# A change to a kernel

A Trainium2 kernel in raw Bass. Each change is traced through the code before it is run; then its result is given, and at the end why.

## The inputs

From the reference program:

~~~python
kernel_name = 'mk_gnn_resnorm_d4_gnn_r16_836a42'
~~~

The reference program's inputs, by name, type and shape:

~~~text
x: float32 [6250, 128]
src: int32 [100000]
dst: int32 [100000]
edge_attr_10: float32 [100000, 10]
edge_attr_4: float32 [100000, 4]
node_vec1: float32 [6250, 1]
L0_gnn_W_sc0: float32 [32, 32]
L0_gnn_W_sc1: float32 [32, 32]
L0_gnn_W_l10: float32 [32, 32]
L0_gnn_W_l11: float32 [32, 32]
L0_gnn_W_l20: float32 [64, 32]
L0_gnn_W_l21: float32 [64, 32]
L0_gnn_W_fc1: float32 [10, 100]
L0_gnn_W_fc2: float32 [100, 128]
L1_gnn_W_msg: float32 [128, 128]
L1_gnn_b_msg: float32 [128]
L1_gnn_W_att: float32 [256, 1]
L1_gnn_b_att: float32 [1]
L1_gnn_W_ih: float32 [384, 128]
L1_gnn_b_ih: float32 [384]
L1_gnn_W_hh: float32 [384, 128]
L1_gnn_b_hh: float32 [384]
L1_gnn_gamma: float32 [128]
L1_gnn_beta: float32 [128]
L2_gnn_W0: float32 [128, 128]
L2_gnn_b0: float32 [128]
L2_gnn_cw0: float32 [4]
L2_gnn_cb0: float32 [1]
L2_gnn_a0: float32 [1]
L2_gnn_g0: float32 [128]
L2_gnn_be0: float32 [128]
L2_gnn_blank0: float32 [128]
L2_gnn_W1: float32 [128, 128]
L2_gnn_b1: float32 [128]
L2_gnn_cw1: float32 [4]
L2_gnn_cb1: float32 [1]
L2_gnn_a1: float32 [1]
L2_gnn_g1: float32 [128]
L2_gnn_be1: float32 [128]
L2_gnn_blank1: float32 [128]
L3_gnn_enc_W: float32 [128, 128]
L3_gnn_enc_b: float32 [128]
L3_gnn_Wl0: float32 [256, 128]
L3_gnn_bl0: float32 [256]
L3_gnn_Wr0: float32 [256, 128]
L3_gnn_Wl1: float32 [256, 256]
L3_gnn_bl1: float32 [256]
L3_gnn_Wr1: float32 [256, 256]
L3_gnn_Wl2: float32 [256, 256]
L3_gnn_bl2: float32 [256]
L3_gnn_Wr2: float32 [256, 256]
L3_gnn_Wl3: float32 [128, 256]
L3_gnn_bl3: float32 [128]
L3_gnn_Wr3: float32 [128, 256]
L3_gnn_g0: float32 [256]
L3_gnn_b0: float32 [256]
L3_gnn_g1: float32 [256]
L3_gnn_b1: float32 [256]
L3_gnn_g2: float32 [256]
L3_gnn_b2: float32 [256]
L3_gnn_dec_W: float32 [128, 128]
L3_gnn_dec_b: float32 [128]
~~~

## The kernel

This version passes the check below. Parts that the changes do not touch are left out, as marked.

~~~python
import itertools
import math
from contextlib import ExitStack
import concourse.bass as bass
from concourse import mybir
F32 = mybir.dt.float32
I32 = mybir.dt.int32
F16 = mybir.dt.float16
BF16 = mybir.dt.bfloat16
ALU = mybir.AluOpType
ACT = mybir.ActivationFunctionType
DVE_E = mybir.EngineType.DVE
# ... lines 13 to 15 left out
P = 128
N_NODES = 6250
N_EDGES = 100000
BLOCKS = -(-N_NODES // P)
NP = BLOCKS * P
GROUP_TILES = 4
RING = 4
GROUPS = 196
EDGE_TILES = -(-N_EDGES // P)
TILES = GROUPS * GROUP_TILES
ITERS = GROUPS // RING
WIN = 128
REGION = 6400
CHUNK = 448
# ... lines 30 to 32 left out
BASIS = 10
SLOTS = 4
# ... lines 35 to 69 left out
HOT_TILES, DENSE_TILES = 468, 576
HOT_GROUPS = HOT_TILES // GROUP_TILES
COLD_GROUPS = GROUPS - HOT_GROUPS
NEAR_NODES, LATE_FROM, LATE_TO = 2304, 2204, 3442
# ... lines 74 to 86 left out
SUPER_COLS = NEAR_NODES // SUPERS
STEPS = SUPERS * BLOCKS
GATE_STREAM = 4
PARTS = 3
SLOT_ROWS = 2 * SLOTS + 1
REACHES = [reach_of(group) for group in range(GROUPS)]
# ... lines 93 to 103 left out
BUILD_RINGS, LATE_RINGS = 5, 3
# ... lines 105 to 116 left out
    for share, (_, _, node, end_node, windows, runs) in enumerate(SHARES):
        last = runs[-1][0]
        before = list(itertools.accumulate((WIDTHS[w] - 1 for w in windows), initial=0))
# ... lines 120 to 126 left out
    total, done, found = sum(costs), 0, [[] for _ in range(groups)]
# ... lines 128 to 150 left out
    width = min(CHUNK, N_NODES - chunk * CHUNK) if isinstance(chunk, int) else CHUNK
# ... lines 152 to 169 left out
    def ps(self, name, shape):
        return self.stack.enter_context(self.nc.psum_tensor(f"{self.name}_{name}_ps", shape, F32))
    def sem(self, name):
        self.sems.append(self.nc.alloc_semaphore(f"{self.name}_{name}", self.first + len(self.sems)))
        return self.sems[-1]
# ... lines 175 to 185 left out
def cols(region, start, width):
    return region[:, bass.ds(start, width)]
# ... lines 188 to 213 left out
def first_table_phase(nc, X, table, rhs, row_scale, clear, weight_terms, edge_in, left, parts, terms, edges_loaded, split_stored):
    SUB = 7
# ... lines 216 to 308 left out
def split_table_phase(nc, name, sources, table, params, rhs, room, clear=()):
    K, TURNS = len(sources), 4
    width = rhs[0].shape[-1]
    SUB = 4
# ... lines 313 to 315 left out
    with Scope(nc, name) as s:
# ... lines 317 to 339 left out
        def _(act):
            def make_stage(i):
# ... lines 342 to 344 left out
                for k in range(K):
                    scale, shift = params[k]
                    ins = nc.scalar.activation(stage[:, i % 3, k, 0:n * P], sources[k][:, at:at + n * P], ACT.Relu,
                                               bias=shift, scale=scale)
# ... lines 349 to 394 left out
def norm_product_phase(nc, name, X, table, ident, eps, rhs, bias, plus=None, parts=None, rest=None, clear=(),
                       loads=None, room_free=()):
    SUB = 7
    W, count, width = SUB * P, BLOCKS // SUB, rhs.shape[-1]
    with Scope(nc, name) as s:
        stats, mv = s.sb("stats", [P, 2, SUB, 6]), s.sb("mv", [P, 2, SUB, 2])
        sd, rs, nm = s.sb("sd", [P, 2, SUB]), s.sb("rs", [P, 2, SUB]), s.sb("nm", [P, 2, SUB])
        rows = s.sb("rows", [P, 2, SUB, P])
        found = s.sb("found", [P, 2, SUB, width]) if parts is None else rest
# ... lines 404 to 444 left out
        def _(act):
# ... lines 446 to 451 left out
            def normalise(i):
# ... lines 453 to 456 left out
                for b in range(SUB):
                    ins = nc.scalar.activation(rows[:, c, b, :], turned[:, c, b * P:(b + 1) * P], ACT.Identity,
                                               bias=nm[:, c, b:b + 1], scale=rs[:, c, b:b + 1])
# ... lines 460 to 566 left out
        def _(sp):
            if loads is not None:
                loads.issue(sp)
            for i in range(count):
                c = i % 2
                into = table[i * W:(i + 1) * W, :].rearrange("(b p) f -> p b f", p=P)
# ... lines 573 to 580 left out
def norm_table_phase(nc, name, X, table, ident, eps, plus, normed_by=None, keep=True, loads=None, blank_row=None):
    SUB = 7
    W, count = SUB * P, BLOCKS // SUB
    with Scope(nc, name) as s:
        stage = s.sb("stage", [P, 2, W])
        stats, mv = s.sb("stats", [P, 2, SUB, 6]), s.sb("mv", [P, 2, SUB, 2])
# ... lines 587 to 608 left out
        def _(act):
            def scaled_addend(i):
                if i >= 2:
                    act.wait_ge(staged, i - 1)
                nc.scalar.activation(addend[:, i % 2, :], plus[:, i * W:(i + 1) * W], ACT.Identity, bias=normed_by[1],
                                     scale=normed_by[0]).then_inc(addend_made, 1)
# ... lines 615 to 617 left out
            def normalise(i):
# ... lines 619 to 624 left out
                for b in range(SUB):
                    ins = nc.scalar.activation(rows[:, c, b, :], turned[:, c, b * P:(b + 1) * P], ACT.Identity,
                                               bias=nm[:, c, b:b + 1], scale=rs[:, c, b:b + 1])
# ... lines 628 to 716 left out
def batchnorm_params_phase(nc, name, items, stats, eps):
    with Scope(nc, name) as s:
        K = len(items)
# ... lines 720 to 723 left out
        def _(dve):
            for k in range(K):
                nc.vector.bn_aggr(mv[:, k, :], stats[k]).then_inc(aggregated, 1)
            for k, (gamma, beta, scale, shift) in enumerate(items):
# ... lines 728 to 730 left out
                nc.vector.tensor_tensor(scale, rs[:, k:k + 1], gamma, ALU.mult).then_inc(step, 1)
                dve.wait_ge(step, 3 * k + 2)
                nc.vector.tensor_tensor(ms[:, k:k + 1], mv[:, k, 0:1], scale, ALU.mult).then_inc(step, 1)
# ... lines 734 to 736 left out
        def _(act):
            for k in range(K):
                act.wait_ge(aggregated, k + 1)
                nc.scalar.activation(sd[:, k:k + 1], mv[:, k, 1:2], ACT.Sqrt, bias=eps[:, 0:1]).then_inc(rooted, 1)
def add_normed_phase(nc, name, out, base, H, scale, shift):
    cuts = [0, NP // 2, NP]
    with Scope(nc, name) as s:
# ... lines 744 to 746 left out
        def _(act):
            for a, b in zip(cuts, cuts[1:]):
                nc.scalar.activation(H[:, a:b], H[:, a:b], ACT.Identity, bias=shift, scale=scale).then_inc(normed, 1)
# ... lines 750 to 754 left out
def added_table_phase(nc, name, base, H, scale, shift, into, table, ident, loads, blank_row):
    SUB = 7
    W, count = SUB * P, BLOCKS // SUB
    with Scope(nc, name) as s:
# ... lines 759 to 765 left out
        def _(act):
            for i in range(count):
                if i >= 2:
                    act.wait_ge(added, i - 1)
                nc.scalar.activation(addend[:, i % 2, :], H[:, i * W:(i + 1) * W], ACT.Identity, bias=shift,
                                     scale=scale).then_inc(addend_made, 1)
# ... lines 772 to 843 left out
        self.before = tiles(extra["dst_before"])
# ... lines 845 to 857 left out
def tensor_pass(nc, gathers, name, table, width, idx, rel, iota, bases, aggs, extra):
    A = 2
    with Scope(nc, name) as s:
# ... lines 861 to 863 left out
        gathered = gathers.sems
# ... lines 865 to 921 left out
        def _(act):
            def silu(q):
# ... lines 924 to 926 left out
                nc.scalar.activation(hidden[:, q % 2, :], hidden_ps[0:HID, :], ACT.Silu,
                                     scale=1.0 / math.sqrt(BASIS)).then_inc(hidden_made, 1)
            def weigh(q):
                act.wait_ge(weight_made, q + 1)
                for t in range(GROUP_TILES):
                    scaled = weight_ps[:, q % 2, t * P:(t + 1) * P].rearrange("p (c u) -> p c u", u=MUL)[:, 0:4:2, :]
                    ins = nc.scalar.activation(scaled, scaled, ACT.Copy,
                                               scale=cols(extra["edge_attr"], (q * GROUP_TILES + t) * 4, 1))
# ... lines 935 to 990 left out
        def _(dve):
            def add_up(q, r, start):
# ... lines 993 to 995 left out
                for a, region in enumerate(aggs):
                    into = cols(region, start, REACHES[q])
                    nc.vector.tensor_tensor(into, into, sums[:, r, a * WIN:a * WIN + REACHES[q]], ALU.add).then_inc(added, 1)
            def operands(i, h):
# ... lines 1000 to 1013 left out
                dve.wait_ge(gathered[h], gathers.count(h, GROUP_TILES * (i + 1)))
# ... lines 1015 to 1040 left out
def gate_pass(nc, gathers, name, table, idx, rel, iota_half, bases, dense, agg, extra):
    G, width = GROUP_TILES, P + 1
# ... lines 1043 to 1049 left out
    x, slot_sums, own = extra["x"], extra["slot_sums"], extra["own"]
    with Scope(nc, name) as s:
# ... lines 1052 to 1068 left out
        gathered = gathers.sems
# ... lines 1070 to 1077 left out
        own_summed, own_stored = s.sem("own_summed"), s.sem("own_stored")
# ... lines 1079 to 1091 left out
        def _(sp):
            for n in range(STEPS):
# ... lines 1094 to 1097 left out
                sp.dma_start(messages[:, k, :], table[b * P:(b + 1) * P, :]).then_inc(streamed[k], 16)
# ... lines 1099 to 1114 left out
        def _(act):
            def gates(n):
                k, b, u = n % GATE_STREAM, n % BLOCKS, n // BLOCKS
                if b == 0:
                    act.wait_ge(at_dense_summed, u + 1)
                    nc.scalar.activation(at_dense[:], gate_ps[:, 0:SUPER_COLS], ACT.Identity).then_inc(at_dense_kept, 1)
# ... lines 1121 to 1124 left out
                nc.scalar.activation(gates_of(n), at_dense[:], ACT.Sigmoid,
                                     bias=messages[:, k, P:width]).then_inc(gates_made, 1)
            def keep_own(i):
                act.wait_ge(own_summed, i + 1)
# ... lines 1129 to 1139 left out
            for j in range(COLD_GROUPS):
# ... lines 1141 to 1150 left out
                act.wait_ge(gathered[h], gathers.count(h, G * (j // RING) + tiles_of(HOT_GROUPS + j)))
# ... lines 1152 to 1158 left out
        def _(pe):
# ... lines 1160 to 1167 left out
            def own_products(i):
# ... lines 1169 to 1171 left out
                ins.then_inc(own_summed, 1)
# ... lines 1173 to 1221 left out
        def _(dve):
# ... lines 1223 to 1273 left out
            def add_up(j, start, hot_starts):
# ... lines 1275 to 1279 left out
                into = cols(agg, start, reach)
                nc.vector.tensor_tensor(into, into, sums[:, r, 0:reach], ALU.add).then_inc(added, 1)
                if j > 0:
                    dve.wait_ge(slots_added, slot_adds(j))
                into = slot_sums[0:SLOT_ROWS, bass.ds(start, reach)]
                nc.vector.tensor_tensor(into, into, sums[0:SLOT_ROWS, r, slots_at:slots_at + reach],
                                        ALU.add).then_inc(slots_added, 1)
                for c, (hot_start, g) in enumerate(zip(hot_starts, beside(j))):
                    dve.wait_ge(slots_added, slot_adds(j) + 1 + c)
                    into, at = slot_sums[0:SLOT_ROWS, bass.ds(hot_start, REACHES[g])], hot_slots_at[c]
                    nc.vector.tensor_tensor(into, into, sums[0:SLOT_ROWS, r, at:at + REACHES[g]],
                                            ALU.add).then_inc(slots_added, 1)
            def add_dense(u, groups):
# ... lines 1293 to 1297 left out
                into = agg[:, u * SUPER_COLS:(u + 1) * SUPER_COLS]
                nc.vector.tensor_tensor(into, into, kept if u < SUPERS - 1 else dense_ps[:, 0:SUPER_COLS], ALU.add).then_inc(dense_added, 1)
# ... lines 1300 to 1311 left out
            for j in range(COLD_GROUPS):
# ... lines 1313 to 1317 left out
                if j > 0:
                    if (j - 1) % RING == 0:
                        count = min(RING, COLD_GROUPS - j + 1)
                        starts = load_bases(DVE_E, bases, HOT_GROUPS + j, count)
                        hot_starts = load_bases(DVE_E, bases, PAIRED + j, count)
# ... lines 1323 to 1327 left out
            if last % RING == 0:
                starts = load_bases(DVE_E, bases, HOT_GROUPS + 1 + last, 1)
                hot_starts = load_bases(DVE_E, bases, PAIRED + 1 + last, 1)
            add_up(last, starts[last % RING], starts_beside(last))
            for u in range(SUPERS):
                if last_group[u] + 2 >= COLD_GROUPS:
                    add_dense(u, COLD_GROUPS)
            dve.wait_ge(slots_added, slot_adds(COLD_GROUPS))
# ... lines 1336 to 1342 stand in the diff
    most_cols = max(nodes for _, _, nodes, _ in supers)
    sage_cols, bank_cols = A * most_cols, -(-most_cols // 512) * 512
    steps = len(supers) * BLOCKS
    words = most_cols + PARTS * width
    stream = 4
    steps_in = spread_over([supers[n // BLOCKS][2] for n in range(steps)], cold_groups - 1) + [[]]
    own_in = [[i for i in range(BLOCKS) if 1 + i * (cold_groups - 2) // BLOCKS == j] for j in range(cold_groups)]
    last_group = [next(j for j in range(cold_groups) if BLOCKS * (u + 1) - 1 in steps_in[j]) for u in range(len(supers))]
    slot_tiles = [sum(tiles_of(hot_groups + j) for j in range(h, cold_groups, RING)) for h in range(RING)]
    fresh = own["outs"][0] is not aggs[0]
    stats_in = [[] for _ in range(cold_groups + 1)]
    for chunk in range(CHUNKS if stats is not None else 0):
        node, to = chunk * CHUNK, (chunk + 1) * CHUNK
        summed_by = next((j for j in range(cold_groups) if LEAST_NODES[hot_groups + j] >= to), cold_groups)
# ... lines 1357 to 1363 left out
    with Scope(nc, name) as s:
# ... lines 1365 to 1368 left out
        if A == 2:
            kept = room[:, ring_words:ring_words + sage_cols]
            rel_half = room[:, ring_words + sage_cols:ring_words + sage_cols + cold_groups * G // 2].bitcast(F16)
            z_at = ring_words + sage_cols + cold_groups * G // 2
            z_block = room[:, z_at:z_at + len(own["sources"]) * P].rearrange("p (k f) -> p k f", f=P)
            scaled_sums = s.sb("scaled_sums", [P, A, WIN])[:]
            assert z_at + len(own["sources"]) * P <= NP
        else:
            kept = s.sb("kept", [P, sage_cols])[:]
            rel_half = room[:, ring_words:ring_words + cold_groups * G // 2].bitcast(F16)
            small = room[:, REGION - (1 + len(own["sources"])) * P:]
            scaled_sums, z_block = (small[:, a * P:b * P].rearrange("p (k f) -> p k f", f=P)
                                    for a, b in ((0, 1), (1, 1 + len(own["sources"]))))
# ... lines 1382 to 1395 stand in the diff
        @block.sync
        def _(sp):
            for n in range(steps):
                k, b, u = n % stream, n % BLOCKS, n // BLOCKS
                if n == 1:
# ... lines 1401 to 1403 left out
                counts, first, nodes, _ = supers[u]
                sp.dma_start(counts_ring[:, k, 0:nodes], counts[b, :, first:first + nodes]).then_inc(streamed[k], 16)
                sp.dma_start(table_ring[:, k, most_cols:words], table[b * P:(b + 1) * P, :]).then_inc(streamed[k], 16)
# ... lines 1407 to 1409 left out
        def _(pool):
            for j in range(cold_groups):
# ... lines 1412 to 1414 left out
                for t in range(tiles_of(hot_groups + j)):
                    at = (hot_groups + j) * G + t
                    nc.gpsimd.indirect_dma_start(
                        rows[:, h, t, :], None, table, bass.IndirectOffsetOnAxis(ap=idx[:, at:at + 1], axis=0)
                    ).then_inc(gathered[h], 16)
        @block.scalar
        def _(act):
            def make_z(i):
                if i > 0:
# ... lines 1424 to 1457 stand in the diff
                if b == 0 and u > 0:
                    pe.wait_ge(dense_kept, u * A)
                pe.wait_ge(streamed[k], 32 * (n // stream + 1))
                nodes = supers[u][2]
                for a in range(A):
                    for part in range(PARTS):
                        from_table = most_cols + part * width + a * P
                        for at in range(0, nodes, 512):
                            to = min(at + 512, nodes)
                            ins = nc.tensor.matmul(dense_ps[:, a * bank_cols + at:a * bank_cols + to],
                                                   table_ring[:, k, from_table:from_table + P], counts_ring[:, k, at:to],
                                                   start=(b == 0 and part == 0), stop=(b == BLOCKS - 1 and part == PARTS - 1))
                ins.then_inc(stepped, 1)
            def decode_weights():
# ... lines 1472 to 1491 stand in the diff
                pe.wait_ge(gathered[h], gathers.count(h, G * (j // RING) + tiles_of(hot_groups + j)))
                reach = REACHES[hot_groups + j]
                for a in range(A):
                    for t in range(G):
                        for part in range(PARTS):
                            at = part * width + a * P
# ... lines 1498 to 1501 left out
        def _(dve):
            last_add = {}
            def load_bases(source, at, count):
# ... lines 1505 to 1519 left out
            def add_up(j, start):
# ... lines 1521 to 1525 left out
                for a in range(A):
                    ins = nc.vector.tensor_tensor(scaled_sums[:, a, 0:reach], sums[:, r, a * P:a * P + reach],
                                                  cols(inv_count, start, reach), ALU.mult)
                ins.then_inc(scaled, 1)
                dve.wait_ge(scaled, j + 1)
                for a in range(A):
                    into = cols(aggs[a], start, reach)
                    after_last_add(a)
                    nc.vector.tensor_tensor(into, into, scaled_sums[:, a, 0:reach], ALU.add).then_inc(added, 1)
                    last_add[a] = (added, j * A + a + 1)
            def add_own(i):
                dve.wait_ge(own_summed, i + 1)
                M = len(own["outs"])
# ... lines 1539 to 1548 stand in the diff
                        last_add[m] = (own_added, i + 1)
            def keep_dense(u):
                _, _, nodes, node = supers[u]
                if u > 0:
                    dve.wait_ge(dense_added, u * A)
                dve.wait_ge(stepped, (u + 1) * BLOCKS)
                for a in range(A):
                    at = a * most_cols
                    nc.vector.tensor_tensor(kept[:, at:at + nodes], dense_ps[:, a * bank_cols:a * bank_cols + nodes],
                                            inv_count[:, node:node + nodes], ALU.mult).then_inc(dense_kept, 1)
            def add_dense(u):
                _, _, nodes, node = supers[u]
                for a in range(A):
                    dve.wait_ge(dense_kept, u * A + a + 1)
                    after_last_add(a)
                    into = aggs[a][:, node:node + nodes]
                    nc.vector.tensor_tensor(into, into, kept[:, a * most_cols:a * most_cols + nodes],
                                            ALU.add).then_inc(dense_added, 1)
                    last_add[a] = (dense_added, u * A + a + 1)
            def count_up(j):
                for a in range(A if stats_in[j] else 0):
                    after_last_add(a)
                    for chunk in stats_in[j]:
                        chunk_stats(nc, stats[a], aggs[a], chunk)
            def keep_decoded():
                wl, wr, _, _, dec_b, out_b = decode
# ... lines 1575 to 1584 stand in the diff
                one_hots(j)
                if j > 0:
                    if (j - 1) % RING == 0:
                        starts = load_bases(bases, hot_groups + j, min(RING, cold_groups - j + 1))
                    add_up(j - 1, starts[(j - 1) % RING])
                    for i in own_in[j - 1]:
                        add_own(i)
                for u in range(len(supers)):
# ... lines 1593 to 1596 left out
            add_up(cold_groups - 1, load_bases(bases, GROUPS, 1)[0])
# ... lines 1598 to 1606 left out
        self.shift = sb("far_shift", [P, WINDOWS])
# ... lines 1608 to 1610 left out
        self.passes, self.gathers = 0, [0, 0]
def prep_phase(nc, rel, bases, offsets, key, low, hot_rel, src_idx, wide_iota, far, inputs, ident, loads, pieces, pieces_loaded,
               last_loads, rooms):
    with Scope(nc, "prep") as s:
# ... lines 1615 to 1636 left out
        def _(sp):
# ... lines 1638 to 1641 left out
            sp.dma_start(base_bc[:], inputs["bases"][0:1, 1:1 + GROUPS].broadcast_to([P, GROUPS])).then_inc(loaded, 16)
            sp.dma_start(bases[:], inputs["bases"]).then_inc(loaded, 16)
            sp.dma_start(base_cols[:].rearrange("p a k -> p (a k)"), inputs["base_cols"]).then_inc(loaded, 16)
            sp.dma_start(starts[:], inputs["win_start"]).then_inc(loaded, 16)
            sp.dma_start(hot_room, inputs["hot_room"].broadcast_to([P, DENSE_TILES])).then_inc(loaded, 16)
            sp.dma_start(hot_least, inputs["hot_least"].broadcast_to([P, DENSE_TILES])).then_inc(loaded, 16)
            sp.dma_start(hot_base, inputs["hot_base"].broadcast_to([P, DENSE_TILES])).then_inc(loaded, 16)
            sp.dma_start(hot_width, inputs["hot_width"].broadcast_to([P, DENSE_TILES])).then_inc(loaded, 16)
            sp.dma_start(reach_bc[:], inputs["reach"].broadcast_to([P, GROUPS])).then_inc(loaded, 16)
            sp.dma_start(before_bc[:], inputs["before_least"].broadcast_to([P, GROUPS])).then_inc(loaded, 16)
# ... lines 1652 to 1762 left out
def far_pass(nc, far, name, kind, table, width, hot_groups, src_dram, rel, iota, bases, aggs, extra, stats=None):
    tensor, gate, plain = kind == "tensor", kind == "gate", kind == "sum"
    A = 1 if gate else 2 if tensor else width // P
    T, dense_groups = GROUP_TILES, 0 if tensor else hot_groups
    turn = far.passes // 3
    far_gathered, before = far.gathered[turn], far.gathers[turn]
    with Scope(nc, name) as s:
        idx = s.sb("idx", [P, T], I32)
# ... lines 1771 to 1810 left out
        def _(sp):
            def body(w, g, _, missed):
                sp.wait_ge(done, w)
                sp.sem_inc(sp_tick, 1)
                sp.dma_start(idx[:], cols(src_dram, g * T, T)).then_inc(loaded, 16)
                if tensor:
                    sp.dma_start(edge_in[:], cols(extra["edge_in"], g * (T * P), T * P)).then_inc(loaded, 16)
# ... lines 1818 to 1829 left out
        def _(act):
            if tensor:
                def body(w, g, _, missed):
                    act.wait_ge(hidden_summed, w)
                    nc.scalar.activation(hidden[:], hidden_ps[0:HID, 0:T * P], ACT.Silu,
                                         scale=1.0 / math.sqrt(BASIS)).then_inc(hidden_made, 1)
                    act.wait_ge(far_gathered, w * (16 * T) + before)
                    for t in range(T):
                        ins = nc.scalar.activation(y_ea0[:, t, :], rows[:, t, :], ACT.Copy,
                                                   scale=cols(extra["edge_attr"], g * (T * 4) + t * 4, 1))
# ... lines 1840 to 1889 left out
        def _(dve):
# ... lines 1891 to 1895 left out
            def body(w, g, start, missed):
# ... lines 1897 to 1902 left out
                else:
                    nc.vector.tensor_scalar(past[:], r, float(WIN), None, ALU.is_ge)
                    nc.vector.tensor_scalar(moved[:], r, cols(far.shift, w, 1), None, ALU.add).then_inc(step, 1)
                dve.wait_ge(step, w * 2 - 1)
                nc.vector.tensor_tensor(match[:], iota[:].unsqueeze(1).broadcast_to(shape),
                                        moved[:].unsqueeze(2).broadcast_to(shape), ALU.is_equal).then_inc(step, 1)
# ... lines 1909 to 1948 left out
                for a, (ps, rws, region) in enumerate(targets):
                    into = region[0:rws, bass.ds(start, WIN)]
# ... lines 1951 to 1999 left out
def gru_phase(nc, X, agg, H, hidden_r, hidden_n, w, stats, slot_sums, slot_idx, inv_count, ident, room):
    W, count, C = 2 * CHUNK, CHUNKS // 2, SLOT_ROWS
    with Scope(nc, "gru") as s:
# ... lines 2003 to 2013 left out
        empty, source = (room[:, at:at + BLOCKS * SLOTS].rearrange("p (b c) -> p b c", c=SLOTS) for at in (empty_at, source_at))
# ... lines 2015 to 2044 left out
        def _(act):
            def body(i, c):
# ... lines 2047 to 2051 left out
                nc.scalar.activation(chunks(z[:, c, :]), sums(z_ps), ACT.Sigmoid, bias=w["b_z"]).then_inc(z_gated, 1)
                act.wait_ge(mixed, i + 1)
                nc.scalar.activation(n[:, c, :], pre_n[:, c, :], ACT.Tanh, bias=w["b_in"]).then_inc(tanhed, 1)
            looped_pairs(act, count, body)
        @block.gpsimd
        def _(pool):
            def body(i, c):
                pool.wait_ge(tanhed, i + 1)
                nc.gpsimd.tensor_tensor(d[:, c, :], cols(X, i * W, W), n[:, c, :], ALU.subtract).then_inc(d_made, 1)
# ... lines 2061 to 2064 left out
        def _(dve):
            def finish(i, c):
                dve.wait_ge(e_made, i + 1)
                nc.vector.tensor_tensor(cols(H, i * W, W), e[:, c, :], n[:, c, :], ALU.add).then_inc(done, 1)
# ... lines 2069 to 2072 left out
            def body(i, c):
# ... lines 2074 to 2079 left out
                nc.vector.tensor_tensor(rh[:, c, :], r[:, c, :], cols(hidden_n, i * W, W), ALU.mult).then_inc(weighed, 1)
# ... lines 2081 to 2101 left out
class BlankRow:
    def __init__(self, nc, s, loads, blank, w_T, b_row, same, table, ident):
        self.nc, self.loads, self.blank, self.w_T, self.b_row, self.table = nc, loads, blank, w_T, b_row, table
        self.ident, self.same = ident, same
        self.ps, self.row = s.ps("blank_ps", [1, 512]), s.sb("blank_row", [1, P])
        self.summed, self.added, self.stored = s.sem("blank_summed"), s.sem("blank_added"), s.sem("blank_stored")
    def product(self, pe):
        pe.wait_ge(self.loads.loaded, self.loads.total)
        self.nc.tensor.matmul(self.ps[:, 0:P], self.blank, self.w_T, start=True, stop=True).then_inc(self.summed, 1)
    def add_bias(self, dve):
# ... lines 2112 to 2114 left out
        self.nc.vector.tensor_tensor(self.row[:], self.ps[:, 0:P], self.b_row, ALU.add).then_inc(self.added, 1)
    def store(self, sp):
        sp.wait_ge(self.added, 1)
        sp.dma_start(self.table[N_NODES:N_NODES + 1, :], self.row[:]).then_inc(self.stored, 16)
# ... lines 2119 to 2121 left out
def store_last(sp, table, rows, at, stored):
# ... lines 2123 to 2125 left out
    sp.dma_start(table[at:last, :].rearrange("(b p) f -> p b f", p=P), rows[:, 0:full, :]).then_inc(stored, 16)
    for a, b in ((0, even), (even, N_NODES - last), (N_NODES + 1 - last, P)):
        sp.dma_start(table[last + a:last + b, :], rows[a:b, full, :]).then_inc(stored, 16)
class LateBuild:
    def __init__(self, nc, s, share, part, key, low, offsets, same, iota, dense, stages, stored, room=None):
        self.key_from, _, _, _, self.windows, self.runs = SHARES[share]
# ... lines 2132 to 2138 left out
        if room is None:
            ring = s.sb("hot_key", [P, LATE_RINGS, keys], BF16)
            room = s.sb("hot_low", [P, 2, GROUP_TILES, P], BF16), [ring[:, r, :] for r in range(LATE_RINGS)]
# ... lines 2142 to 2153 left out
        _, values = self.nc.values_load_multi_w_load_instructions(
            self.offsets[0:1, at:at + 1], engines=[engine], min_val=0, max_val=most,
            skip_runtime_bounds_check_because="a window begins within the one before it")
# ... lines 2157 to 2203 left out
    def evict(self, act, w):
# ... lines 2205 to 2211 left out
        if w == first and self.empties(q):
            half = self.columns(q) // 2
            self.nc.scalar.activation(self.stage_words(q).rearrange("p (b d) -> p b d", d=half),
                                      self.iota[:, 0:half].unsqueeze(1).broadcast_to([P, BLOCKS, half]),
                                      ACT.Copy, scale=0.0).then_inc(self.emptied, 1)
# ... lines 2217 to 2235 left out
def sort_phase(nc, gathers, name, X, H, table, slot_idx, w, ident, stats, spread, late, own):
    SUB, TURNED = 7, 3
    slot_uses = [len(range(b, BLOCKS, SUB)) for b in range(SUB)]
    with Scope(nc, name) as s:
        rows = s.sb("rows", [P, SUB, SLOTS, P])
        t1, t2, t3 = s.sb("t1", [P, SLOTS, P]), s.sb("t2", [P, 2, SLOTS, P]), s.sb("t3", [P, 2, P])
# ... lines 2242 to 2245 left out
        gathered = gathers.sems
# ... lines 2247 to 2268 left out
        def _(pe):
            def finish(n):
# ... lines 2271 to 2275 left out
                nc.tensor.matmul(turned[:, r, 0:P], own[:], X[:, n * P:(n + 1) * P], start=False, stop=True).then_inc(flipped, 1)
# ... lines 2277 to 2288 left out
        def _(act):
            def lowest(n):
# ... lines 2291 to 2293 left out
                nc.scalar.activation(least[:, n % 2, :], t2[:, n % 2, 0, :], ACT.Identity, bias=w["cb"],
                                     scale=w["cw"][:, 0:1]).then_inc(least_made, 1)
            def finish(n):
                act.wait_ge(flipped, n + 1)
                nc.scalar.activation(cols(H, n * P, P), turned[:, n % TURNED, 0:P], ACT.Copy).then_inc(done, 1)
# ... lines 2299 to 2312 left out
        def _(dve):
# ... lines 2314 to 2316 left out
            nc.vector.tensor_scalar(own[:], ident[:], w["a"], None, ALU.mult).then_inc(own_made, 1)
            for n in range(BLOCKS):
                b, c = n % SUB, n % 2
                turn = build.turns(n, BLOCKS)
                dve.wait_ge(gathered[b], gathers.count(b, SLOTS * (n // SUB + 1)))
# ... lines 2322 to 2336 left out
                nc.vector.tensor_tensor(t3[:, 1, :], t2[:, c, 1, :], t2[:, c, 2, :], ALU.max).then_inc(ticked, 1)
# ... lines 2338 to 2354 left out
def sage_phase(nc, name, means, wl, outs, stats):
    M, K = len(outs), len(means)
# ... lines 2357 to 2388 left out
def gnn_kernel(nc, inp, out):
    Scope.turn = Loads.count = 0
    gathers = Gathers(nc, 7)
    sbuf = ExitStack()
    with sbuf:
# ... lines 2394 to 2397 left out
        X, A, B, C, D, E = (sb(n, [P, REGION]) for n in ("x", "ra", "rb", "rc", "rd", "re"))
        rel = sb("rel", [P, TILES + GROUP_TILES])
        src_idx = sb("src_idx", [P, TILES], I32)
        bases = sb("bases", [1, GROUPS + 2], I32)
# ... lines 2402 to 2406 left out
        scale, shift = sb("scale", [P, 2]), sb("shift", [P, 2])
        stats = sb("stats", [P, BLOCKS * 6])
# ... lines 2409 to 2419 left out
        def far_edges(name, kind, table, width, hot_groups, aggs, stats=None, **extra):
# ... lines 2421 to 2424 left out
        room = D[:, room_at:room_at + GATE_STREAM * (P + 1)]
        assert room_at + GATE_STREAM * (P + 1) + 3 * GROUP_TILES * SLOT_ROWS <= REGION
        with ExitStack() as st:
            def w(name, shape):
                return st.enter_context(nc.sbuf_tensor(name, shape, F32))
            wsc, wa, wb = w("wsc", [P, P]), w("wa", [P, P]), w("wb", [P, P])
            early = st.enter_context(ExitStack())
            def early_w(name, shape, dt=F32):
                return early.enter_context(nc.sbuf_tensor(name, shape, dt))
# ... lines 2434 to 2529 left out
            with ExitStack() as st:
                def w(name, shape, dt=F32):
                    return st.enter_context(nc.sbuf_tensor(name, shape, dt))
# ... lines 2533 to 2536 left out
                gsum, iota_half = w("gsum", [P, 2]), w("iota_half", [P, WIN], F16)
# ... lines 2538 to 2554 left out
                gate_extra = dict(w_dst=wdst[:], x=X, src=src, low=src, high=high, dst=dst, hot_rel=hot_rel, room=room,
# ... lines 2556 to 2558 left out
                                  own=[(whh[:, 0:P], B, gsum[:, 0:1]), (whh[:, 2 * P:3 * P], C, gb[:, 5:6])])
# ... lines 2560 to 2565 left out
        with ExitStack() as st:
            def w(name, shape, dt=F32):
                return st.enter_context(nc.sbuf_tensor(name, shape, dt))
            keys_iota, same = w("keys_iota", [P, KEYS], F16), w("same", [P, P], BF16)
            wT, brow, vec, sc = ([w(f"{n}{k}", shape) for k in range(2)]
# ... lines 2571 to 2579 left out
            for k, src in enumerate((X, B)):
# ... lines 2581 to 2586 left out
                batchnorm_params_phase(nc, f"bn2{k}", [(vec[k][:, 0:1], vec[k][:, 1:2], scale[:, 0:1], shift[:, 0:1])],
                                       [stats[:]], eps)
            add_normed_phase(nc, "res21", B, B, A, scale[:, 0:1], shift[:, 0:1])
        with ExitStack() as st:
            def w(name, shape, dt=F32):
                return st.enter_context(nc.sbuf_tensor("sage_" + name, shape, dt))
            H = 2 * P
            iota_half = w("iota_half", [P, WIN], F16)
            vec = w("avec", [P, 3 + 3 * 6])
            early = w("early", [P, 7 * P])
            enc, dec, enc_b = (early[:, n * P:(n + 1) * P] for n in range(3))
# ... lines 2598 to 2610 stand in the diff
                               rest=E[:, 0:2 * 7 * P].rearrange("p (c b f) -> p c b f", c=2, b=7), clear=[A[:], C[:, NP:REGION]],
                               loads=loads, room_free=[(late_stored[c], 16 * len(range(c, len(LATE_RUNS), 2))) for c in range(2)])
# ... lines 2613 to 2619 stand in the diff
                if k == 1:
                    keep.await_all()
                if k > 0:
# ... lines 2623 to 2629 stand in the diff
                else:
                    hot_tiles, supers = DENSE_TILES, [(dense[0], u * NEAR_NODES // 2, NEAR_NODES // 2, u * NEAR_NODES // 2) for u in range(2)]\
# ... lines 2632 to 2638 stand in the diff
                    restore = Loads(nc, "restore", [(X[:, 0:NP], x_kept)])
                    restore.start()
                if k == 0:
                    sage_phase(nc, "sage0", aggs, [wl[0][:, 0, :]], outs, chunk_halves)
                if k < 3:
                    g, b = inp_cols(vec, k, 1), inp_cols(vec, k, 2)
# ... lines 2645 to 2651 stand in the diff
    at = 3 + layer * 6 + 2 * what
    return vec[:, at:at + 2]
def host_layout(inputs):
    import numpy as np
    g = {k: np.asarray(v) for k, v in inputs.items()}
    E_PAD = TILES * P
# ... lines 2658 to 2673 left out
    before = []
# ... lines 2675 to 2679 left out
    bases = np.zeros((1, GROUPS + 2), dst.dtype)
# ... lines 2681 to 2721 left out
    o["g_ih"], o["g_hh"] = g[p + "W_ih"].T, g[p + "W_hh"].T
    o["g_vec"] = np.stack([*g[p + "b_ih"].reshape(3, P), *g[p + "b_hh"].reshape(3, P), g[p + "gamma"], g[p + "beta"]], 1)
    p = "L2_gnn_"
    for k in range(2):
        o[f"s_w{k}"], o[f"s_b{k}"] = g[p + f"W{k}"].T, g[p + f"b{k}"][None, :]
# ... lines 2727 to 2733 stand in the diff
    v = [g[p + "enc_b"], g[p + "dec_b"], g[p + "bl3"]]
    for k in range(3):
        for n in (f"bl{k}", f"g{k}", f"b{k}"):
            v += [*g[p + n].reshape(2, P)]
    o["a_vec"] = np.stack(v, 1)
    o["a_enc_b"] = g[p + "enc_b"][None, :]
# ... lines 2740 to 2757 left out
~~~

## The check

Each version is built for the chip and then run in the instruction-level simulator with its race detector on. The run must end, and the outputs must be finite and agree with the reference within bounds. A version can fail by a data race, a semaphore race, a deadlock, NaN or inf, wrong values, a read of memory that it has not written, or a refusal by the build. The simulator fills memory that was never written with NaN and refuses most reads of bytes that still belong to an earlier tile.

## Change 1, to the kernel above

~~~diff
--- before.py
+++ after.py
@@ -1336,7 +1336,7 @@
     gathers.end_phase(slot_tiles)
 def width_of(tile):
     return next(width for width, end in zip(WIDTHS, HOT_CUTS[1:]) if tile < end)
-def sage_pass(nc, gathers, name, table, width, hot_tiles, supers, idx, rel, iota_half, bases, room, aggs, own, inv_count, stats=None, decode=None):
+def sage_pass(nc, gathers, name, table, width, hot_tiles, supers, idx, rel, iota_half, bases, room, aggs, own, inv_count, stats=None, decode=None, fold=None):
     A, G = width // P, GROUP_TILES
     hot_groups = hot_tiles // G
     cold_groups = GROUPS - hot_groups
@@ -1382,14 +1382,16 @@
             assert ring_words + cold_groups * G // 2 <= REGION - (1 + len(own["sources"])) * P
         sums = s.ps("sums", [P, 2, 512])
         own_ps = s.ps("own", [P, 512])
-        encoded_ps = s.ps("encoded", [P, 512]) if own["enc"] is not None else None
+        width_of_outs = len(own["outs"]) * P
+        folded_ps = s.ps("folded", [P, 512]) if fold is not None else None
+        bias = own["bias"] if fold is None else fold[2]
         dense_ps = s.ps("dense", [P, A * bank_cols])
         gathered = gathers.sems
         halved, hot_made, summed, scaled, added = (s.sem(n) for n in ("halved", "hot_made", "summed", "scaled", "added"))
         streamed = [s.sem(f"streamed{k}") for k in range(stream)]
         stepped, dense_kept, dense_added = (s.sem(n) for n in ("stepped", "dense_kept", "dense_added"))
-        z_encoded, z_made, own_summed, own_added = (s.sem("z_encoded"), s.sem("z_made"), s.sem("own_summed"),
-                                                    s.sem("own_added"))
+        z_made, own_summed, own_added = s.sem("z_made"), s.sem("own_summed"), s.sem("own_added")
+        encoder_folded, weights_folded = s.sem("encoder_folded"), s.sem("weights_folded")
         own_tick = s.sem("own_tick")
         decode_summed, decoded = s.sem("decode_summed"), s.sem("decoded")
         block = s.block()
@@ -1424,34 +1426,26 @@
                     act.wait_ge(own_summed, i)
                     act.sem_inc(own_tick, 1)
                 for k, source in enumerate(own["sources"]):
-                    if own["enc"] is not None:
-                        act.wait_ge(z_encoded, i + 1)
-                        ins = nc.scalar.activation(z_block[:, k, :], encoded_ps[:, 0:P], ACT.Identity,
-                                                   bias=own["enc"][1])
-                    else:
-                        scale, shift = own["params"][k]
-                        ins = nc.scalar.activation(z_block[:, k, :], cols(source, i * P, P), ACT.Relu,
-                                                   bias=shift, scale=scale)
+                    scale, shift = own["params"][k]
+                    ins = nc.scalar.activation(z_block[:, k, :], cols(source, i * P, P), ACT.Relu,
+                                               bias=shift, scale=scale)
                 ins.then_inc(z_made, 1)
-            for j in range(cold_groups):
+            for j in range(cold_groups if fold is None else 0):
                 for i in own_in[j]:
                     make_z(i)
         @block.tensor
         def _(pe):
-            def encode(i):
-                if i > 0:
-                    pe.wait_ge(z_made, i)
-                nc.tensor.matmul(encoded_ps[:, 0:P], own["enc"][0], cols(own["sources"][0], i * P, P),
-                                 start=True, stop=True).then_inc(z_encoded, 1)
             def own_term(i):
                 if i > 0:
                     pe.wait_ge(own_added, i)
-                pe.wait_ge(z_made, i + 1)
+                if fold is None:
+                    pe.wait_ge(z_made, i + 1)
                 K = len(own["sources"])
                 for m in range(len(own["outs"])):
                     for k in range(K):
+                        z = z_block[:, k, :] if fold is None else cols(own["sources"][k], i * P, P)
                         ins = nc.tensor.matmul(own_ps[:, m * P:(m + 1) * P], own["wr"][k][:, m * P:(m + 1) * P],
-                                               z_block[:, k, :], start=(k == 0), stop=(k == K - 1))
+                                               z, start=(k == 0), stop=(k == K - 1))
                 ins.then_inc(own_summed, 1)
             def dense_step(n):
                 k, b, u = n % stream, n % BLOCKS, n // BLOCKS
@@ -1472,20 +1466,26 @@
                 wl, wr, dec, bias = decode[0:4]
                 for j, (weights, k) in enumerate(((wl, 0), (wl, 1), (wr, 0), (wr, 1))):
                     nc.tensor.matmul(own_ps[:, j * P:(j + 1) * P], weights[:, k, :], dec, start=True, stop=True)
-                nc.tensor.matmul(encoded_ps[:, 0:1], dec, bias, start=True, stop=True).then_inc(decode_summed, 1)
+                nc.tensor.matmul(folded_ps[:, 0:1], dec, bias, start=True, stop=True).then_inc(decode_summed, 1)
+            def fold_encoder():
+                enc_rows, enc_bias, _ = fold
+                wr = own["wr"][0]
+                for m in range(len(own["outs"])):
+                    nc.tensor.matmul(folded_ps[:, 1 + m:2 + m], wr[:, m * P:(m + 1) * P], enc_bias, start=True, stop=True)
+                nc.tensor.matmul(folded_ps[:, P:P + width_of_outs], enc_rows, wr, start=True, stop=True).then_inc(encoder_folded, 1)
             if decode is not None:
                 decode_weights()
+            if fold is not None:
+                fold_encoder()
+                pe.wait_ge(weights_folded, 1)
+            if decode is not None:
                 pe.wait_ge(decoded, 1)
-            if own["enc"] is not None:
-                encode(0)
             for j in range(cold_groups):
                 h, r = j % RING, j % 2
                 for n in steps_in[j]:
                     dense_step(n)
                 for i in own_in[j]:
                     own_term(i)
-                    if own["enc"] is not None and i + 1 < BLOCKS:
-                        encode(i + 1)
                 if j >= 2:
                     pe.wait_ge(scaled, j - 1)
                 pe.wait_ge(hot_made, j + 1)
@@ -1539,10 +1539,10 @@
                 for m, out in enumerate(own["outs"]):
                     into, found = cols(out, i * P, P), own_ps[:, m * P:(m + 1) * P]
                     if fresh:
-                        ins = nc.vector.tensor_scalar(into, found, own["bias"][:, m:m + 1], None, ALU.add)
+                        ins = nc.vector.tensor_scalar(into, found, bias[:, m:m + 1], None, ALU.add)
                     else:
                         after_last_add(m)
-                        ins = nc.vector.scalar_tensor_tensor(into, found, own["bias"][:, m:m + 1], into, ALU.add, ALU.add)
+                        ins = nc.vector.scalar_tensor_tensor(into, found, bias[:, m:m + 1], into, ALU.add, ALU.add)
                 ins.then_inc(own_added, 1)
                 if not fresh:
                     for m in range(M):
@@ -1575,10 +1575,20 @@
                 dve.wait_ge(decode_summed, 1)
                 nc.vector.tensor_copy(wl[:].rearrange("p k m -> p (k m)"), own_ps[:, 0:2 * P])
                 nc.vector.tensor_copy(wr[:].rearrange("p k m -> p (k m)"), own_ps[:, 2 * P:4 * P])
-                nc.vector.tensor_tensor(out_b, encoded_ps[:, 0:1], dec_b, ALU.add).then_inc(decoded, 1)
+                if fold is not None:
+                    dve.wait_ge(encoder_folded, 1)
+                nc.vector.tensor_tensor(out_b, folded_ps[:, 0:1], dec_b, ALU.add).then_inc(decoded, 1)
+            def keep_folded():
+                _, _, folded_bias = fold
+                dve.wait_ge(encoder_folded, 1)
+                nc.vector.tensor_copy(own["wr"][0], folded_ps[:, P:P + width_of_outs])
+                nc.vector.tensor_tensor(folded_bias, folded_ps[:, 1:1 + len(own["outs"])], own["bias"], ALU.add).then_inc(weights_folded, 1)
+                dve.wait_ge(weights_folded, 1)
             nc.vector.tensor_copy(rel_half, rel[:, hot_groups * G:TILES]).then_inc(halved, 1)
             if decode is not None:
                 keep_decoded()
+            if fold is not None:
+                keep_folded()
             dve.wait_ge(halved, 1)
             starts = []
             for j in range(cold_groups):
@@ -2598,13 +2608,13 @@
             first_w = [early[:, n * P:(n + 2) * P].rearrange("p (k m) -> p k m", k=1) for n in (3, 5)]
             wl = [first_w[0]] + [w(f"wl{k}", [P, 2, P if k == 3 else H]) for k in range(1, 4)]
             wr = [first_w[1]] + [w(f"wr{k}", [P, 2, P if k == 3 else H]) for k in range(1, 4)]
+            decoded_b, folded_b, enc_rows = w("decoded_b", [P, 1]), w("folded_b", [P, 2]), w("enc_rows", [P, P])
             flat = "p k m -> p (k m)"
             loads = Loads(nc, "sage", [(vec[:], inp["a_vec"]), (enc[:], inp["a_enc"]), (dec[:], inp["a_dec"]),
-                                       (enc_b[:], inp["a_enc_b"].broadcast_to([P, P])),
+                                       (enc_b[:], inp["a_enc_b"].broadcast_to([P, P])), (enc_rows[:], inp["a_enc_rows"]),
                                        (iota_half[:], inp["wide_iota"][:, 0:WIN])]
                        + [(wl[k][:].rearrange(flat), inp[f"a_wl{k}"]) for k in range(4)]
                        + [(wr[k][:].rearrange(flat), inp[f"a_wr{k}"]) for k in range(4)])
-            decoded_b = w("decoded_b", [P, 1])
             t3 = dram("table_sage0", (NP, PARTS * P), BF16)
             norm_product_phase(nc, "tab30", X, t3, ident, eps, enc[:], enc_b, plus=B,
                                parts=D[:, 0:7 * PARTS * P].bitcast(BF16).rearrange("p (c b t f) -> p c b t f", c=2, b=7, t=PARTS),
@@ -2613,7 +2623,7 @@
             x_kept = dram("x_kept", (P, NP))
             keep = Loads(nc, "keep", [(x_kept, X[:, 0:NP])])
             keep.start()
-            sources, params, encoder, tab = [X], None, (enc[:], vec[:, 0:1]), t3
+            sources, params, tab = [X], None, t3
             for k, (aggs, outs) in enumerate([([A], [D, E]), ([A, B], [A, B]), ([D, E], [D, E]), ([A], [A])]):
                 K, width = len(sources), len(aggs) * P
                 room = X if k in (1, 2) else B
@@ -2623,7 +2633,7 @@
                     tab = dram(f"table_sage{k}", (NP, PARTS * width), BF16)
                     split_table_phase(nc, f"tab3{k}", sources, tab, params, [wl[k][:, j, :] for j in range(K)],
                                       room, clear=[r[:] for r in aggs])
-                own = dict(sources=sources, params=params, enc=encoder, wr=[wr[k][:, j, :] for j in range(K)],
+                own = dict(sources=sources, params=params, wr=[wr[k][:, j, :] for j in range(K)],
                            outs=outs, bias=inp_cols(vec, k, 0) if k < 3 else decoded_b[:])
                 if len(aggs) == 2:
                     hot_tiles, supers = HOT_TILES, [(dense[0], u * SUPER_COLS, SUPER_COLS, u * SUPER_COLS) for u in range(SUPERS)]
@@ -2632,7 +2642,8 @@
                         + [(dense[1], 0, LATE_COLS, LATE_FROM)]
                 sage_pass(nc, gathers, f"pass3{k}", tab, width, hot_tiles, supers, src_idx, rel, iota_half, bases, room, aggs, own, C,
                           stats=chunk_halves if k in (1, 2) else None,
-                          decode=(wl[3], wr[3], dec, vec[:, 2:3], vec[:, 1:2], decoded_b[:]) if k == 0 else None)
+                          decode=(wl[3], wr[3], dec, vec[:, 2:3], vec[:, 1:2], decoded_b[:]) if k == 0 else None,
+                          fold=(enc_rows[:], vec[:, 0:1], folded_b[:]) if k == 0 else None)
                 far_edges(f"pass3{k}_far", "sum", tab, width, hot_tiles // GROUP_TILES, aggs,
                           stats=chunk_halves if k in (1, 2) else None, inv_count=C)
                 if k == 2:
@@ -2645,7 +2656,7 @@
                     batchnorm_params_phase(nc, f"bn3{k}", [(g[:, m:m + 1], b[:, m:m + 1], scale[:, m:m + 1],
                                                             shift[:, m:m + 1]) for m in range(2)], chunk_halves, eps)
                     params = [(scale[:, m:m + 1], shift[:, m:m + 1]) for m in range(2)]
-                    sources, encoder = outs, None
+                    sources = outs
             restore.await_all()
         norm_table_phase(nc, "out", X, out, ident, eps, plus=A, keep=False)
 def inp_cols(vec, layer, what):
@@ -2727,7 +2738,7 @@
         o[f"s_vec{k}"] = np.stack([g[p + f"g{k}"], g[p + f"be{k}"], g[p + f"blank{k}"]], 1)
         o[f"s_sc{k}"] = np.concatenate([g[p + f"cw{k}"], g[p + f"cb{k}"], g[p + f"a{k}"]])[None, :]
     p = "L3_gnn_"
-    o["a_enc"], o["a_dec"] = g[p + "enc_W"].T, g[p + "dec_W"].T
+    o["a_enc"], o["a_dec"], o["a_enc_rows"] = g[p + "enc_W"].T, g[p + "dec_W"].T, g[p + "enc_W"]
     for k in range(4):
         o[f"a_wl{k}"], o[f"a_wr{k}"] = ((g[p + f"Wl{k}"], g[p + f"Wr{k}"]) if k == 3 else
                                         (stack(g[p + f"Wl{k}"].T), stack(g[p + f"Wr{k}"].T)))
~~~

### Trace

1. The diff, hunk by hunk.
- 1336: `sage_pass` gains `fold=None`.
- 1382: PSUM `encoded_ps` becomes `folded_ps` [P, 512]; `bias` is `fold[2]` under a fold; `z_encoded` goes; `encoder_folded` and `weights_folded` come.
- 1424: `make_z` loses the encoder branch; its loop runs zero trips under a fold.
- PE: `encode` goes; under a fold `own_term` skips the `z_made` wait and reads `cols(X, i*P, P)`.
- 1472: the decode bias goes to `folded_ps[:, 0:1]`; `fold_encoder` writes columns 1, 2 and 128:384; PE waits on `weights_folded`.
- 1539: `add_own` reads `bias`.
- 1575: `keep_decoded` waits on `encoder_folded`; `keep_folded` overwrites `own["wr"][0]` and writes `folded_bias`.
- 2598 to 2645: SBUF `folded_b` [P, 2] and `enc_rows` [P, P], one more load, `fold` for k == 0.
- 2727: host array `a_enc_rows = enc_W`, untransposed.

2. Is the algebra kept? A matmul gives `lhsT.T @ rhs`. Before: `enc` = enc_W.T, so z = enc_W @ x + enc_b, and out_m = wr_m.T @ z + bias_m. After: `matmul(folded_ps[:, P:P + width_of_outs], enc_rows, wr)` gives enc_W.T @ wr, [128, 256]. Used as lhsT, its block m gives wr_m.T @ enc_W @ x. The bias columns hold wr_m.T @ enc_bias, with `enc_bias` = `vec[:, 0:1]`, the first column of `v`, `enc_b`. The old activation was Identity, so the fold is linear and differs only in fp32 rounding.

3. Shapes and banks at k == 0. `outs` = [D, E], so `width_of_outs` = 256. `own["wr"][0]` = `wr[0][:, 0, :]` = `early` columns 640:896, [128, 256]. The output 128:384 lies inside one bank of 512 fp32. `folded_ps[:, 1:3]`, `own["bias"]` (`vec[:, 3:5]`) and `folded_b` are all [128, 2]. Each new DVE op has one PSUM input and writes fp32 to SBUF. The one-column matmuls take SBUF fp32 operands and write an aligned fp32 column of PSUM. `folded_ps` exists exactly when `encoded_ps` did (k == 0), so the bank count is unchanged, and `decode` is set only at k == 0, so `folded_ps` is never None there.

4. Do four `start=True` matmuls in one bank spoil each other? The Trainium skill, "PSUM — Partial Sum Buffer", states that the first-matmul flag clears the written bits of the bank and leaves the data. The writes go to column 0, column 1, column 2 and columns 128:384, all disjoint, and each is a single matmul that nothing accumulates onto. All four results stay readable.

5. Bank collision on `folded_ps`. PE writes column 0, increments `decode_summed` to 1, then writes three more times to the bank. A DVE read of column 0 after `decode_summed` alone would collide. The added `dve.wait_ge(encoder_folded, 1)` stands before that read. The increment sits on the last matmul, and the Trainium skill, "TensorE: Matmul & The Clock Gate", states that matmuls end in program order, so it covers all earlier ones. The two `own_ps` copies before it read another bank. No later PE write touches `folded_ps`.

6. Overwrite of `own["wr"][0]`. PE reads it in three fold matmuls; `keep_folded` copies over it after `dve.wait_ge(encoder_folded, 1)`, which orders write after read. PE next reads it in `own_term(0)`, after `pe.wait_ge(weights_folded, 1)`. That increment sits on the `tensor_tensor` that follows the copy, not on the copy. The PSUM page calls the VectorE queue strict FIFO and says engine-attached increments fire at completion; the copy enters the in-order pipe ahead of the incrementing instruction, and the wait is on that completion. `keep_decoded` overwrites `wr[3]`, a different tensor, and `sage_phase` reads `wl[0]`, columns 384:640 of `early`, disjoint from 640:896.

7. `folded_bias` is written and read on DVE. A same-engine read after write needs a wait, and `dve.wait_ge(weights_folded, 1)` closes `keep_folded` before any `add_own`.

8. Deadlock and counts. PE: decode (`decode_summed` = 1), fold (`encoder_folded` = 1), wait `weights_folded`, wait `decoded`. DVE: `halved`, wait `decode_summed`, wait `encoder_folded`, `decoded` = 1, `weights_folded` = 1. Both PE increments precede any PE wait, so no cycle forms. Each new semaphore gets one increment and waits at 1. `pe.wait_ge(decoded, 1)` still precedes `own_term(0)`, the first rewrite of `own_ps`.

9. Waits that go with the removed code. Gone at k == 0: the `z_encoded` waits, both `z_made` waits, and ACT's `own_summed` wait with its `own_tick` increment. They guarded `z_block` and `encoded_ps`, now untouched in this pass. `own_term(0)` has no further wait; `own_term(1)` waits `own_added` >= 1; i = 24 waits 24; i = 48 waits 48 and reads X columns 6144:6272 = NP, within REGION 6400. `add_own(i)` waits `own_summed` >= i + 1, up to 49. `own_ps` stays in strict alternation. No printed line waits on `own_tick`. At k = 1 to 3 the Relu path is unchanged.

10. The read of X by PE. `encode(i)` read the same columns, and `fresh` is true (D is not A), so `add_own` writes D and E, `room` is B, and no printed line of the pass writes X. The `keep` DMA only reads X. X is reused as `room` at k = 1, after `keep.await_all()`.

11. Who writes `enc_rows`? The `sage` load, issued in `norm_product_phase` through `loads.issue(sp)`, one phase before the pass. The lines that wait on `loads.total` and the body of `Loads` are left out. `add_bias`-side code shows the total as a property of the object (`self.loads.total`), not a constant. A new concern: `enc_rows` and `folded_b` are new SBUF addresses, and the DMA into `enc_rows` could overlap space of an earlier phase; the `room_free` handling is left out. How `inp` is declared from the host arrays is left out too.

12. Space and builder limits. SBUF grows by 512 + 8 bytes per partition; the total cannot be formed from the printed lines. Semaphores per pass grow by one (two added, one removed); the budget behind `self.first` is left out. The ACT block is empty at k == 0; the Trainium skill does not say whether that matters, and the printed `far_pass` ACT block begins with a conditional body.

13. Weighing. No printed line shows a fault: the algebra holds, the bank is guarded, counts match and the removed waits guarded only unused buffers. The riskiest new access is the in-place overwrite of `own["wr"][0]`, closed by `dve.wait_ge(encoder_folded, 1)` before it and `pe.wait_ge(weights_folded, 1)` after it. What remains is possible only: SBUF or semaphore space, and the ordering of the `enc_rows` load in unseen lines. The version is expected to pass.

Verdict before the run: it passes the check (chance of passing: 80 in 100).

### Result

The version passed the check. It also gave the right result on a Trainium2 chip.

## Why change 1 passed

A near version failed with a data race:

~~~text
PsumBankConflict: PSUM bank conflict (core 0): DVE READ(pass30_folded_ps) and the earlier PE WRITE(pass30_folded_ps) both use PSUM bank 3, partitions 0-31, and nothing orders them: the earlier instruction is PE instruction #6743 and engine DVE is only synchronized with PE instructions through #6740.
Prior Instruction I-40273 :  PE Matmult out=[dt.float32@pass30_folded_ps_set+128:[[512, 128], [1, 256]]] in=[dt.float32@sage_early_set+640:[[896, 128], [1, 256]], dt.float32@sage_enc_rows_set:[[128, 128], [1, 128]]] start_tensor_calc=True stop_tensor_calc=True tile_size=(128, 128) tile_position=(0, 0)  update:S[pass30_encoder_folded]++1
[cut]
~~~

From that version to this one:

~~~diff
--- before.py
+++ after.py
@@ -1576,4 +1576,6 @@
                 nc.vector.tensor_copy(wl[:].rearrange("p k m -> p (k m)"), own_ps[:, 0:2 * P])
                 nc.vector.tensor_copy(wr[:].rearrange("p k m -> p (k m)"), own_ps[:, 2 * P:4 * P])
+                if fold is not None:
+                    dve.wait_ge(encoder_folded, 1)
                 nc.vector.tensor_tensor(out_b, folded_ps[:, 0:1], dec_b, ALU.add).then_inc(decoded, 1)
             def keep_folded():
~~~

The change puts `fold_encoder` into the PSUM tile `folded_ps`, ahead of `pe.wait_ge(decoded, 1)`. `decode_weights` writes column 0 and raises `decode_summed`; PE then runs `fold_encoder` at once, three more matmuls into columns 1, 2 and 128:384 of the same 512-column bank. The DVE read of `folded_ps[:, 0:1]` in `keep_decoded` shares no column with them. The Trainium skill, "PSUM — Partial Sum Buffer", gives the deciding rule: two engines collide by bank and 32-partition quadrant, even on disjoint columns.

The line that holds it is `dve.wait_ge(encoder_folded, 1)` ahead of that read. The increment sits on the last fold matmul, and the skill's "TensorE: Matmul & The Clock Gate" states that matmuls end in program order.

The near version lacked that wait. Its message names the PE write at `+128` with 256 columns from `sage_enc_rows`, carrying `S[pass30_encoder_folded]++1`. DVE was synchronized through #6740 and the write is #6743: three instructions later, matching the three fold matmuls, so #6740 is likely the `decode_summed` matmul. The DVE read is not printed; it is the `out_b` add, the line the added wait precedes, because the other printed DVE reads of `folded_ps`, in `keep_folded`, already follow `dve.wait_ge(encoder_folded, 1)`. Before the change, `pe.wait_ge(decoded, 1)` stood before `encode(0)`, which protected the same read. Message and skill agree; no chip run of the near version is shown.

The trace in hindsight. Step 5 decided it: it counted three further PE writes to the bank after `decode_summed` and closed on the wait the near version lacked. One remark in step 11 is false: the printed use of `self.loads.total` stands in `BlankRow.product`, a PE wait, not in `add_bias`. Steps 10, 11 and 12 rested on left-out lines: other writers of X, the body of `Loads`, `room_free`, the semaphore budget and SBUF space; step 12 also left open whether the empty ACT block matters. Step 6 leaned on VectorE queue order for an increment placed on the instruction after the copy into `own["wr"][0]`. The build and the simulator run settle space, semaphores and the empty block, and flagged no race on these; the chip run gave the right result.

To carry over. When a change adds matmuls to a PSUM tile that VectorE or ScalarE already reads, check that each such read is ordered after the last matmul into that bank and quadrant that can be in flight, as by a wait on that matmul's increment or a later matmul's, even where the columns are disjoint.
